# A change to a kernel

A Trainium2 kernel in raw Bass. Each change is traced through the code before it is run; then its result is given, and at the end why.

## The inputs

From the reference program:

~~~python
kernel_name = 'mk_gnn_ffn_d1_gnn_r8_6a5747'
~~~

The reference program's inputs, by name, type and shape:

~~~text
x: float32 [1250, 512]
src: int32 [41250]
dst: int32 [41250]
edge_attr_128: float32 [41250, 128]
L0_gnn_W1: float32 [512, 640]
L0_gnn_b1: float32 [512]
L0_gnn_W2: float32 [512, 512]
L0_gnn_b2: float32 [512]
L0_gnn_W_ih: float32 [1536, 512]
L0_gnn_W_hh: float32 [1536, 512]
L0_gnn_b_ih: float32 [1536]
L0_gnn_b_hh: float32 [1536]
L0_gnn_gamma: float32 [512]
L0_gnn_beta: float32 [512]
L0_gnn_run_mean: float32 [512]
L0_gnn_run_var: float32 [512]
L0_ffn_Wq: float32 [512, 512]
L0_ffn_Wgate: float32 [512, 4]
L0_ffn_Wk: float32 [512, 512]
L0_ffn_Wv: float32 [512, 512]
L0_ffn_Wb: float32 [512, 8]
L0_ffn_Wa: float32 [512, 8]
L0_ffn_A_log: float32 [8]
L0_ffn_dt_bias: float32 [8]
L0_ffn_Wg: float32 [512, 512]
L0_ffn_o_norm_weight: float32 [64]
L0_ffn_Wo: float32 [512, 512]
~~~

## The kernel

This version passes the check below. Parts that the changes do not touch are left out, as marked.

~~~python
from contextlib import ExitStack
import numpy as np
import concourse.bass as bass
from concourse import mybir
F32 = mybir.dt.float32
I32 = mybir.dt.int32
ALU = mybir.AluOpType
ACT = mybir.ActivationFunctionType
AX = mybir.AxisListType
RMAX = bass.bass_isa.ReduceOp.max
N = 1250
D = 512
KC = D // 128
TP = 128
NR = 1280
NT = NR // TP
# ... lines 17 to 29 left out
W = 32
NPAD = N + W
C = 32
NC = 40
NTOK = C * NC
assert NTOK == NR
TT = NTOK // 128
H = 8
DK = 64
X = 4
# ... lines 40 to 45 stand in the diff
LN_EPS = 1e-5
BN_EPS = 1e-5
MASKS = (("gt", 128), ("leb", 128), ("lebx", 128), ("bd", 128), ("s0", 128), ("s1", 128), ("le", C), ("eye", C),
         ("mask2", 2 * C), ("lt4", X * X))
MASK_COLS = sum(n for _, n in MASKS)
FIXED = MASK_COLS + 2 * H + 1 + KC * 20
# ... lines 52 to 60 left out
    def then(self, ins):
        self.did(ins)
        self.settle()
def build(nc, io):
    with ExitStack() as ctx:
# ... lines 66 to 69 left out
        psum = ctx.enter_context(nc.psum_tensor("psum", [128, 8, 512], F32))
        ident = sb("ident", [128, 128])
        xt = sb("xt", [TP, NT, D])
        ht = sb("ht", [128, NT, D])
        hT = sb("hT", [128, KC, NTOK])
# ... lines 75 to 110 left out
        f = carve([("kqT", 128, 4 * NC * 2 * C), ("wq", 128, KC * D), ("wv", 128, KC * D), ("wg", 128, KC * D),
                   ("wk", 128, KC * D), ("wo", 128, KC * D), ("dbuf", 128, 2720),
                   ("gw", 128, NC * 24), ("norms", 128, 2 * TT * H)])
        fixed = sb("fixed", [128, FIXED])
        at_ = 0
        for name, n in (*MASKS, ("alog", H), ("dtb", H), ("onorm", 1), ("wsm", KC * 20)):
            f[name] = fixed[:, at_:at_ + n]
            at_ += n
        gate = hT[:, :, :]
        kq = f["kqT"].rearrange("p (q t n) -> p q t n", q=2, t=TT)
        kqT = f["kqT"].rearrange("p (q c h i) -> p q c h i", q=2, c=NC, h=4)
        proj = {n: f[n].rearrange("p (k n) -> p k n", k=KC) for n in ("wq", "wk", "wv", "wg", "wo")}
        wsm = f["wsm"].rearrange("p (k n) -> p k n", k=KC)
        dbuf = f["dbuf"]
        wreg = arena[:, 4 * NC * 2 * C:4 * NC * 2 * C + 8192]
# ... lines 126 to 129 left out
        htf = ht[:, :, :].rearrange("p t n -> p (t n)")
        systems = [x[:, 0:QG * C * C].rearrange("p (q n i) -> p q n i", q=QG, n=C) for x in (accf, htf)]
        Prod = dbuf[:, 1440:1440 + QG * C * C // 4]
        KV_dram = nc.dram_tensor("KV_scratch", [4, NTOK, 256], F32, kind="Internal").ap()
        GW_dram = nc.dram_tensor("GW_scratch", [4, NTOK, 24], F32, kind="Internal").ap()
        L_dram = nc.dram_tensor("L_scratch", [NC * SG * 4, C * C], F32, kind="Internal").ap()
        X_dram = nc.dram_tensor("X_scratch", [NC * SG * 4, C * C], F32, kind="Internal").ap()
        G_dram = nc.dram_tensor("G_scratch", [4, NTOK, 128], F32, kind="Internal").ap()
        A_dram = nc.dram_tensor("A_scratch", [128, NC, SG * C], F32, kind="Internal").ap()
        P_dram = nc.dram_tensor("P_scratch", [NR, D], F32, kind="Internal").ap()
        def take(base, at, n):
            return base[:, at:at + n]
        rg = [x.rearrange("p (g i) -> p g i", g=SG) for x in (take(dbuf, 0, 256), take(accf, 5120, 256))]
        wd = [x.rearrange("p (e i) -> p e i", e=X) for x in (take(dbuf, 256, 128), take(accf, 5376, 128))]
        ex = [take(dbuf, 384 + 256 * q, 256).rearrange("p (g i) -> p g i", g=SG) for q in range(4)]
# ... lines 145 to 151 stand in the diff
        state = take(accf, 4096, 1024)
        qss = [take(accf, 5120 + 512 * q, 512) for q in range(2)]
        kvg = [take(wreg, 512 * q, 512).rearrange("p (c n) -> p c n", c=2) for q in range(2)]
        kqs = [take(wreg, 1024 + 256 * q, 256).rearrange("p (h q n) -> p h q n", h=4, q=2) for q in range(2)]
        resid, ksd, ups = (take(wreg, 1536 + 512 * k, 512) for k in range(3))
        usb = [take(wreg, 3072 + 512 * q, 512) for q in range(2)]
        sdec = take(wreg, 4352, 1024)
        qsum = [take(wreg, 5376 + 128 * q, 128) for q in range(2)]
        qtmp = take(wreg, 5632, 128)
# ... lines 161 to 163 left out
        gate_h = hT[:, :, :].rearrange("p k n -> p (k n)").rearrange("p (c n) -> p c n", c=NC)
        gate_c = hT[:, :, :].rearrange("p k n -> p (k n)").rearrange("p (t n) -> p t n", t=TT)
# ... lines 166 to 168 left out
        rt, at_ = {}, 256
        for name, shape in (("mx", [TT]), ("lg", [TT, X]), ("p", [TT, X]), ("gt", [TT, X, X]), ("eq", [TT, X, X])):
            n = int(np.prod(shape))
            v_ = dbuf[:, at_:at_ + n]
            rt[name] = v_ if len(shape) == 1 else v_.rearrange("p (t e) -> p t e", t=TT) if len(shape) == 2 else \
                v_.rearrange("p (t e g) -> p t e g", t=TT, e=X)
            at_ += n
        small = sb("small", [128, 5 * TT * H + H])
        for k, name in enumerate(("a", "b", "ax", "eb", "y")):
            rt[name] = small[:, k * 80:(k + 1) * 80].rearrange("p (t h) -> p t h", t=TT)
        rt["ea"] = small[:, 400:408]
# ... lines 180 to 185 stand in the diff
            "ea_in0", "ea_in1", "pre_mm", "pre_add", "acc_mm", "oh_ok", "sums_ok", "fold_mm", "acc_add",
            "relu_ok", "out_d", "gather_go", "wih_in", "whh_in", "vec_in",
# ... lines 188 to 194 stand in the diff
        block = ctx.enter_context(nc.Block())
        def passes(eng):
            eng.wait_ge(S["pass_ok"], 1)
            return eng.value_load(npass[0:1, 0:1], min_val=0, max_val=(N + W - 1) // W)
        @block.sync
        def _(sp):
# ... lines 201 to 216 left out
            for k, name in enumerate(("b_ih", "b_hh")):
                sp.dma_start(vec[:, k * 3 * D:(k + 1) * 3 * D], io[name].to_broadcast([TP, 3 * D])).then_inc(S["vec_in"], 16)
            for k, name in enumerate(("gamma", "beta", "run_mean", "run_var")):
                sp.dma_start(vec[:, (6 + k) * D:(7 + k) * D], io[name].to_broadcast([TP, D])).then_inc(S["vec_in"], 16)
            sp.dma_start(wsm, io["wsm"].rearrange("(k p) n -> p k n", p=128)).then_inc(S["wsm_in"], 16)
            sp.dma_start(fixed[:, 0:MASK_COLS], io["cst"]).then_inc(S["cst_in"], 16)
            for name, n in (("alog", H), ("dtb", H)):
                sp.dma_start(f[name], io[name].to_broadcast([128, n])).then_inc(S["cst_in"], 16)
            sp.dma_start(f["onorm"], io["onorm"]).then_inc(S["cst_in"], 16)
            sp.dma_start(proj["wk"], io["wk"].rearrange("(k p) n -> p k n", p=128)).then_inc(S["wk_in"], 16)
            sp.wait_ge(S["gate_mm"], NT)
            sp.dma_start(proj["wq"], io["wq"].rearrange("(k p) n -> p k n", p=128)).then_inc(S["wq_in"], 16)
            sp.wait_ge(S["x1_ok"], NT)
            for name in ("wv", "wg", "wo"):
                sp.dma_start(proj[name], io[name].rearrange("(k p) n -> p k n", p=128)).then_inc(S["wvg_in"], 16)
# ... lines 232 to 244 left out
            def four_in(n):
                hf, g = n // QG, n % QG
                for q in range(2):
                    sp.wait_ge(S[f"lt_st{q}"], 16 * (n + 1))
                sp.dma_start(systems[hf][:, g].rearrange("p n i -> p (n i)"), L_dram[n * 128:(n + 1) * 128, :]).then_inc(S[f"l_in{hf}"], 16)
            for t in range(TT):
                sp.wait_ge(S["kq_ok"], t + 1)
                sp.dma_start(by_head(KV_dram[:, :, 0:128], t), heads(kq[:, 0, t, :])).then_inc(S["kt_st"], 16)
            for p in range(NC // 2):
                q = p % 2
                sp.wait_ge(S["lt_ok"], 2 * p + 2)
                sp.dma_start(L_dram[p * 64:(p + 1) * 64, :].rearrange("(g h) (j i) -> (h j) g i", h=4, j=C),
                             lt2[q].rearrange("p (g i) -> p g i", g=2 * SG)).then_inc(S[f"lt_st{q}"], 16)
                if p % 2 == 1 and p >= 3:
                    four_in((p - 3) // 2)
                sp.wait_ge(S["at_ok"], 2 * p + 2)
                sp.dma_start(A_dram[:, 2 * p:2 * p + 2, :].rearrange("p c n -> p (c n)"), at2[q]).then_inc(S[f"at_st{q}"], 16)
# ... lines 262 to 265 left out
            def load_inverses(g, q):
                for h in range(4):
                    sp.dma_start(xbd[q][32 * h:32 * h + 32, :, :, 32 * (h % 2):32 * (h % 2) + 32].rearrange("p c g i -> p (c g) i"),
                                 X_dram[bass.ds(g * (2 * SG * 4), 2 * SG * 4), :].rearrange("(g h) (j i) -> h j g i", h=4, j=C)[h])\
# ... lines 270 to 279 left out
            for t in range(TT):
                sp.wait_ge(S["z_ok"], 2 * TT + 2 * t + 1)
                sp.dma_start(by_head(KV_dram[:, :, 128:256], t), heads(dbuf[:, (t % 2) * D:(t % 2 + 1) * D])).then_inc(S[f"v_st{t % 2}"], 16)
                sp.wait_ge(S["z_ok"], 2 * TT + 2 * t + 2)
# ... lines 284 to 289 left out
            for q in range(2):
                sp.wait_ge(S[f"v_st{q}"], 16 * TT // 2)
                sp.wait_ge(S[f"at_st{q}"], 16 * NC // 4)
# ... lines 293 to 313 left out
        def _(pool):
            st = Steps(pool, S["pool"])
            nc.gpsimd.iota(a["iota"].bitcast(I32), [[1, W]], base=0, channel_multiplier=0).then_inc(S["consts"], 1)
            st.then(nc.gpsimd.memset(ident[:, :], 0.0))
            nc.gpsimd.memset(a["ones"], 1.0).then_inc(S["consts"], 1)
            nc.gpsimd.affine_select(out=ident[:, :], in_=ident[:, :], compare_op=ALU.not_equal, fill=1.0, base=0,
# ... lines 320 to 334 left out
                    ).then_inc(landed[k % PGN], 16)
            pool.wait_ge(S["gw_in"], 16 * (TT + 4))
            for c in range(NC):
                if c >= 2:
                    pool.wait_ge(S["d_mm"], c - 1)
# ... lines 340 to 346 stand in the diff
            nc.gpsimd.memset(accf[:, 0:5120], 0.0).then_inc(S["zeros"], 1)
            def decay_state(c, hh):
                pool.wait_ge(S[f"s_ok{hh}"], c + 1)
                pool.sem_inc(S["gather_go"], 1)
                nc.gpsimd.tensor_tensor(sdec4[:, :, hh], state4[:, :, hh],
                                        GamC[:, :, bass.ds(c, 1), hh * X:(hh + 1) * X].rearrange("p s c n -> p s (c n)")[:, :, :, None]
                                        .to_broadcast([128, 2, X, DK]), ALU.mult).then_inc(S[f"sd_ok{hh}"], 1)
            def sum_queries(c, q, hh):
# ... lines 355 to 359 left out
                at_ = hh * 256
                nc.gpsimd.tensor_tensor(qtmp, qss[q][:, at_:at_ + 128], qss[q][:, at_ + 128:at_ + 256], ALU.add).then_inc(S["q_sum"], 1)
                pool.wait_ge(S["q_sum"], c * 4 + (2 * hh + 1))
                nc.gpsimd.tensor_tensor(qsum[q][:, hh * 64:hh * 64 + 64], qtmp[:, 0:64], qtmp[:, 64:128], ALU.add).then_inc(S["q_sum"], 1)
# ... lines 364 to 381 left out
        def _(act):
            act.dma_start(w1h, io["w1h_T"].rearrange("(k p) n -> p k n", p=128)).then_inc(S["w1_in"], 16)
            act.dma_start(a["b1"], io["b1"].to_broadcast([TP, D])).then_inc(S["w1_in"], 16)
# ... lines 385 to 388 left out
            def first_hidden_back(t):
                act.wait_ge(S["ln_T"], t + 1)
                nc.scalar.activation(hT[:, :, t * TP:(t + 1) * TP], psum[:, t % 2, :].rearrange("p (k n) -> p k n", k=KC), ACT.Copy)\
                    .then_inc(S["ln_hT"], 1)
            for t in range(NT):
                act.wait_ge(S["ln_mv"], t + 1)
                nc.scalar.activation(rstd[:, t:t + 1], rstd[:, t:t + 1], ACT.Sqrt).then_inc(S["ln_std"], 1)
# ... lines 396 to 415 left out
            for m_ in range(12):
                act.wait_ge(S["agg_mm"], m_ + 1)
                c_, b_ = m_ // 3, m_ % 3
                lo, hi = NR * b_ // 3, NR * (b_ + 1) // 3
                nc.scalar.activation(aggT[:, c_, lo:hi], psum[:, m_ % 8, 0:hi - lo], ACT.Copy).then_inc(S["agg_sb"], 1)
            act.wait_ge(S["bn_pre"], 1)
            nc.scalar.activation(vec[:, 9 * D:10 * D], vec[:, 9 * D:10 * D], ACT.Sqrt).then_inc(S["bn_std"], 1)
            def hidden_back(t):
                act.wait_ge(S["ln_T"], NT + t + 1)
                nc.scalar.activation(hT[:, :, t * TP:(t + 1) * TP],
                                     psum[:, 4 * (t % 2) + 3, 0:KC * TP].rearrange("p (k n) -> p k n", k=KC), ACT.Copy).then_inc(S["ln_hT"], 1)
            for t in range(NT):
# ... lines 428 to 433 left out
                act.wait_ge(S["ln_mv"], NT + t + 1)
                nc.scalar.activation(rstd[:, t:t + 1], rstd[:, t:t + 1], ACT.Sqrt).then_inc(S["ln_std"], 1)
            def routing_exp():
                act.wait_ge(S["cst_in"], 64)
                nc.scalar.activation(rt["ea"], f["alog"], ACT.Exp).then_inc(S["ab_ok"], 1)
                act.wait_ge(S["ab_pre"], 1)
                nc.scalar.activation(rt["p"], rt["lg"], ACT.Exp).then_inc(S["ab_ok"], 1)
# ... lines 441 to 465 stand in the diff
                if c >= 4:
                    act.wait_ge(S["at1_ok"], c - 3)
                nc.scalar.activation(ex[c % 4], psum[:, c % 2, 0:256].rearrange("p (g i) -> p g i", g=SG), ACT.Exp).then_inc(S["e_ok"], 1)
            def value(t):
                act.wait_ge(S["z_mm"], 2 * TT + 2 * t + 1)
                if t >= 2:
                    act.wait_ge(S[f"v_st{t % 2}"], 16 * (t // 2))
                nc.scalar.activation(dbuf[:, (t % 2) * D:(t % 2 + 1) * D], psum[:, VRING[2 * t % 4], :], ACT.Silu).then_inc(S["z_ok"], 1)
            def gate_value(t):
                act.wait_ge(S["z_mm"], 2 * TT + 2 * t + 2)
                nc.scalar.activation(gate[:, :, t * 128:(t + 1) * 128], psum[:, VRING[(2 * t + 1) % 4], :].rearrange("p (k n) -> p k n", k=KC),
                                     ACT.Silu).then_inc(S["z_ok"], 1)
            hidden_back(NT - 1)
            routing_exp()
# ... lines 480 to 493 stand in the diff
                    .then_inc(S["dec_ok"], 1)
            act.wait_ge(S["wvg_in"], 48)
            nc.scalar.activation(f["wo"], f["wo"], ACT.Copy, scale=f["onorm"]).then_inc(S["wo_ok"], 1)
            for t in range(TT):
                value(t)
                gate_value(t)
            act.wait_ge(S["zeros"], 1)
            def stage_keys(c, q):
                nc.scalar.activation(kqs[q], kqT[:, :, bass.ds(c, 1)].rearrange("p q c h i -> p (c h) q i"), ACT.Copy).then_inc(S["kqs"], 1)
# ... lines 503 to 544 left out
            for t in range(TT):
                act.wait_ge(S["cn_a"], t + 1)
                nc.scalar.activation(cstat[:, t, :], cstat[:, t, :], ACT.Sqrt).then_inc(S["cn_b"], 1)
# ... lines 548 to 551 left out
        def _(pe):
            pe.wait_ge(S["consts"], 3)
            def first_hidden_T(t):
# ... lines 555 to 557 left out
                for k in range(KC):
                    m = nc.tensor.transpose(psum[:, t % 2, k * TP:(k + 1) * TP], ht[:, t, k * 128:(k + 1) * 128], ident[:, :])
# ... lines 560 to 580 left out
            with pe.Fori(0, n + 1) as p:
# ... lines 582 to 589 left out
                def acc(u):
# ... lines 591 to 596 left out
                    for j in range(GB):
                        k = GB * u + j
                        nc.tensor.matmul(psum[W * j:W * j + W, 4, :], oh[:, b % 2, k - b * BODY, :], rl[:, k % RLN, :],
                                         start=(u % GT == 0), stop=(u == last), skip_group_check=True,
                                         tile_position=(0, W * j)).then_inc(S["acc_mm"], 1)
                def fold(b):
                    pe.wait_ge(S["acc_add"], p * G + (b * GB + 1))
                    pe.wait_ge(S["oh_ok"], p * (2 * NB) + (2 * b + 2))
                    nc.tensor.matmul(psum[:, 7, 0:GB * W], a["ones"], cnt[:, b % 2, :], start=True, stop=True, skip_group_check=True)
                    pe.wait_ge(S["sums_ok"], p * NB + (b + 2))
                    for c in range(KC):
                        m = nc.tensor.transpose(psum[:, 6, c * 128:(c + 1) * 128], a["sums"][:, c * 128:(c + 1) * 128], ident[:, :])
# ... lines 609 to 620 left out
            for m_ in range(12):
                c_, b_ = m_ // 3, m_ % 3
                lo, hi = NR * b_ // 3, NR * (b_ + 1) // 3
                if m_ >= 8:
                    pe.wait_ge(S["agg_sb"], m_ - 7)
                for k in range(KC):
                    nc.tensor.matmul(psum[:, m_ % 8, 0:hi - lo], w2[:, k, c_ * 128:(c_ + 1) * 128], accT[:, k, lo:hi],
                                     start=(k == 0), stop=False)
                nc.tensor.matmul(psum[:, m_ % 8, 0:hi - lo], rows[0:1, c_ * 128:(c_ + 1) * 128], accT[0:1, KC, lo:hi],
                                 start=False, stop=True).then_inc(S["agg_mm"], 1)
            def hidden_T(t):
                pe.wait_ge(S["ln_h"], NT + t + 1)
                for k in range(KC):
                    m = nc.tensor.transpose(psum[:, 4 * (t % 2) + 3, k * TP:(k + 1) * TP], ht[0:TP, t, k * 128:(k + 1) * 128],
                                            ident[0:TP, 0:TP])
# ... lines 636 to 638 left out
            for t in range(NT):
# ... lines 640 to 643 left out
                for g_ in range(3):
                    for k in range(KC):
                        m = nc.tensor.matmul(psum[0:TP, q + g_, :], aggT[:, k, rows_], wih[:, k, g_ * D:(g_ + 1) * D],
                                             start=(k == 0), stop=(g_ == 2 and k == KC - 1))
                    if g_ == 2 and t >= 2:
                        pe.wait_ge(S["ln_hT"], NT + t - 1)
                    for k in range(KC):
                        m = nc.tensor.matmul(psum[0:TP, q + g_ + (g_ == 2), :], hT[:, k, rows_], whh[:, k, g_ * D:(g_ + 1) * D],
                                             start=(g_ == 2 and k == 0), stop=(k == KC - 1))
# ... lines 653 to 659 stand in the diff
                    pe.wait_ge(S["z_ok"], m_ - 3)
                elif m_ == 3:
                    pe.wait_ge(S["gate_rd"], 3 * NT)
# ... lines 663 to 669 stand in the diff
                for k in range(KC):
                    m = nc.tensor.matmul(psum[:, 3, t * 20:(t + 1) * 20], hT[:, k, t * 128:(t + 1) * 128], wsm[:, k, :],
                                         start=(k == 0), stop=(k == KC - 1), skip_group_check=True)
                m.then_inc(S["sm_mm"], 1)
            def transpose_tile(q, t):
                m_ = q * TT + t
                pe.wait_ge(S["kq_ok"], m_ + 1)
                if m_ >= 2:
# ... lines 678 to 687 stand in the diff
                pe.wait_ge(S["rg_ok"], c + 1)
                if c >= 2:
                    pe.wait_ge(S["e_ok"], c - 1)
# ... lines 691 to 710 stand in the diff
            pe.wait_ge(S["ln_hT"], NT + NT - 1)
            for t in range(NT - 1):
                route(t)
            hidden_T(NT - 1)
            project(0, 0, "wk")
            pe.wait_ge(S["ln_hT"], NT + NT)
            route(NT - 1)
# ... lines 718 to 733 stand in the diff
            project(2 * TT + 1, 0, "wg")
            pe.wait_ge(S["e_ok"], NC)
            pe.wait_ge(S["at_ok"], NC)
            for k_, name in enumerate(("leb", "gt", "s0", "s1", "lebx")):
                nc.tensor.matmul(psum[:, DECAYS[k_], 0:NC * SG], f[name], gw[:, :, 0:SG], start=True, stop=True).then_inc(S["dec_mm"], 1)
# ... lines 739 to 741 left out
            pe.wait_ge(S["at_ok"], NC)
            pe.wait_ge(S["zeros"], 1)
            def from_state(c, q, hh):
# ... lines 745 to 748 left out
                for w_ in range(2):
                    for s_ in range(2):
                        for h2 in range(2):
                            at_ = 64 * s_ + 32 * (h2 ^ w_)
                            m = nc.tensor.matmul(psum[at_:at_ + 32, 4 * hh + w_, 0:256], kqs[q][64 * h2:64 * h2 + 64, 2 * hh + s_, 1 - w_, :],
                                                 state[64 * h2:64 * h2 + 64, (2 * s_ + hh) * 256:(2 * s_ + hh) * 256 + 256],
                                                 start=True, stop=True, skip_group_check=True, tile_position=(64 * h2, at_))
                    m.then_inc(S[f"ks_mm{hh}"], 1)
            def solve(c, r, i, hh, first):
# ... lines 758 to 763 left out
                for e in range(X):
                    g_ = hh * X + e
                    for s_ in range(2):
                        rows_ = slice(64 * s_, 64 * s_ + 64)
                        m = nc.tensor.matmul(psum[rows_, 4 * hh + 2, e * 64:(e + 1) * 64], xbd[r // 2][rows_, r % 2, g_, :], resid[rows_, g_ * 64:(g_ + 1) * 64],
                                             start=True, stop=True, skip_group_check=True)
                m.then_inc(S[f"u_mm{hh}"], 1)
            def add_to_state(c, r, i, hh):
# ... lines 772 to 776 left out
                for s_ in range(2):
                    for h2 in range(2):
                        rows_ = slice(64 * s_ + 32 * h2, 64 * s_ + 32 * h2 + 32)
                        m = nc.tensor.matmul(psum[64 * h2:64 * h2 + 64, 4 * hh + s_, 256:512], kvg[r // 2][rows_, r % 2, hh * 64:hh * 64 + 64],
                                             ups[rows_, hh * 256:hh * 256 + 256], start=True, stop=True, skip_group_check=True,
                                             tile_position=(64 * s_ + 32 * h2, 64 * h2))
                m.then_inc(S[f"su_mm{hh}"], 1)
            def attend(c, r, i, hh, first):
# ... lines 785 to 790 left out
                for e in range(X):
                    g_ = hh * X + e
                    for s_ in range(2):
                        rows_ = slice(64 * s_, 64 * s_ + 64)
                        m = nc.tensor.matmul(psum[rows_, 4 * hh + 3, 0:64], abd[r // 2][rows_, r % 2, g_, :], usb[r % 2][rows_, g_ * 64:(g_ + 1) * 64],
                                             start=(e == 0), stop=(e == X - 1), skip_group_check=True)
# ... lines 797 to 838 left out
        def _(v):
            st = Steps(v, S["dve"])
            def normalise(t):
                v.wait_ge(S["ln_std"], t + 1)
                st.then(nc.vector.reciprocal(rstd[:, t:t + 1], rstd[:, t:t + 1]))
                nc.vector.tensor_scalar(ht[:, t, :], xt[:, t, :], mv[:, t, 0:1], rstd[:, t:t + 1],
                                        ALU.subtract, ALU.mult).then_inc(S["ln_h"], 1)
            def node_product_out(t):
# ... lines 847 to 849 left out
                nc.vector.tensor_tensor(pw[:, t % 4, :], psum[:, 2 + t % 4, :], a["b1"], ALU.add).then_inc(S["P_sb"], 1)
            for t in range(NT):
# ... lines 852 to 854 left out
                nc.vector.tensor_scalar(rstd[:, t:t + 1], mv[:, t, 1:2], LN_EPS, None, ALU.add).then_inc(S["ln_mv"], 1)
# ... lines 856 to 891 left out
            with v.Fori(0, n + 1) as p:
# ... lines 893 to 903 left out
                def add(k):
# ... lines 905 to 910 left out
                def onehot(b):
# ... lines 912 to 918 left out
                    nc.vector.tensor_reduce(cnt[:, b % 2, :].rearrange("p (j w) -> p j w", j=GB),
                                            oh[:, b % 2, 0:nt, :].rearrange("p (t j) w -> p j w t", j=GB), AX.X, ALU.add).then_inc(S["oh_ok"], 1)
                def acc_add(b, j):
# ... lines 922 to 925 left out
                    nc.vector.tensor_tensor(accT[:, :, bass.ds(s, W)], accT[:, :, bass.ds(s, W)],
                                            psum[:, 6:8, :].rearrange("p b n -> p (b n)")[:, 0:(KC + 1) * 128]
                                            .rearrange("p (c n) -> p c n", c=KC + 1)[:, :, j * W:(j + 1) * W], ALU.add).then_inc(S["acc_add"], 1)
# ... lines 929 to 944 left out
            nc.vector.tensor_scalar(rvar, rvar, BN_EPS, None, ALU.add).then_inc(S["bn_pre"], 1)
# ... lines 946 to 951 left out
            for t in range(NT):
# ... lines 953 to 955 left out
                nc.vector.tensor_tensor(rz.rearrange("p (g n) -> p g n", g=2), psum[0:TP, q:q + 2, :],
                                        bias_rz.rearrange("p (g n) -> p g n", g=2), ALU.add).then_inc(S["rz_pre"], 1)
                nc.vector.tensor_tensor(hn, psum[0:TP, q + 3, :], bias_hn, ALU.add).then_inc(S["gate_rd"], 1)
                nc.vector.tensor_tensor(nn, psum[0:TP, q + 2, :], bias_in, ALU.add).then_inc(S["gate_rd"], 1)
                v.wait_ge(S["rz"], t + 1)
                v.wait_ge(S["gate_rd"], 3 * t + 2)
                nc.vector.tensor_tensor(hn, hn, rz[:, 0:D], ALU.mult).then_inc(S["gate_rd"], 1)
                v.wait_ge(S["gate_rd"], 3 * t + 3)
                nc.vector.tensor_tensor(nn, nn, hn, ALU.add).then_inc(S["n_pre"], 1)
                v.wait_ge(S["n_ok"], t + 1)
                st.then(nc.vector.tensor_tensor(new, ht[0:TP, t, :], nn, ALU.subtract))
                st.then(nc.vector.tensor_tensor(new, new, rz[:, D:2 * D], ALU.mult))
                st.then(nc.vector.tensor_tensor(new, new, nn, ALU.add))
                st.then(nc.vector.tensor_tensor(new, new, gamma, ALU.mult))
                st.then(nc.vector.tensor_tensor(new, new, beta, ALU.add))
                st.then(nc.vector.tensor_tensor(new, new, ht[0:TP, t, :], ALU.add))
                nc.vector.tensor_tensor(xt[:, t, :], xt[:, t, :], new, ALU.add).then_inc(S["x1_ok"], 1)
# ... lines 973 to 975 left out
                nc.vector.tensor_scalar(rstd[:, t:t + 1], mv[:, t, 1:2], LN_EPS, None, ALU.add).then_inc(S["ln_mv"], 1)
                v.wait_ge(S["ln_std"], NT + t + 1)
                st.then(nc.vector.reciprocal(rstd[:, t:t + 1], rstd[:, t:t + 1]))
                nc.vector.tensor_scalar(ht[0:TP, t, :], xt[:, t, :], mv[:, t, 0:1], rstd[:, t:t + 1],
                                        ALU.subtract, ALU.mult).then_inc(S["ln_h"], 1)
            def routing():
# ... lines 982 to 984 left out
                def over(x, *shape):
                    return x.to_broadcast([128, *shape])
                st.then(nc.vector.tensor_reduce(rt["mx"], sm[:, :, 16:20], AX.X, ALU.max))
                nc.vector.tensor_tensor(rt["lg"], sm[:, :, 16:20], over(rt["mx"][:, :, None], TT, X), ALU.subtract).then_inc(S["ab_pre"], 1)
                st.then(nc.vector.tensor_tensor(rt["a"], sm[:, :, 0:8], over(f["dtb"][:, None, :], TT, H), ALU.add))
                st.then(nc.vector.tensor_scalar(rt["t1"], rt["a"], -1.0, None, ALU.mult))
                nc.vector.tensor_tensor(rt["ax"], rt["a"], rt["t1"], ALU.max).then_inc(S["ab_pre"], 1)
                nc.vector.tensor_copy(rt["b"], sm[:, :, 8:16]).then_inc(S["ab_pre"], 1)
                v.wait_ge(S["ab_ok"], 2)
                p_ = rt["p"]
                st.then(nc.vector.tensor_reduce(rt["mx"], p_, AX.X, ALU.add))
                st.then(nc.vector.reciprocal(rt["mx"], rt["mx"]))
                st.then(nc.vector.tensor_tensor(p_, p_, over(rt["mx"][:, :, None], TT, X), ALU.mult))
# ... lines 998 to 1000 left out
                st.then(nc.vector.tensor_tensor(rt["eq"], rt["eq"], over(f["lt4"].rearrange("p (a b) -> p a b", a=X)[:, None], TT, X, X), ALU.mult))
                st.then(nc.vector.tensor_tensor(rt["gt"], rt["gt"], rt["eq"], ALU.add))
                st.then(nc.vector.tensor_reduce(rt["lg"], rt["gt"], AX.X, ALU.add))
                st.then(nc.vector.tensor_scalar(rt["lg"], rt["lg"], 2.0, None, ALU.is_lt))
                st.then(nc.vector.tensor_tensor(p_, p_, rt["lg"], ALU.mult))
                st.then(nc.vector.tensor_reduce(rt["mx"], p_, AX.X, ALU.add))
                st.then(nc.vector.reciprocal(rt["mx"], rt["mx"]))
                st.then(nc.vector.tensor_tensor(p_, p_, over(rt["mx"][:, :, None], TT, X), ALU.mult))
                st.then(nc.vector.tensor_scalar(rt["lg"], p_, 0.0, None, ALU.is_gt))
                v.wait_ge(S["ab_ok"], 4)
                st.then(nc.vector.tensor_scalar(rt["eb"], rt["eb"], 1.0, None, ALU.add))
                st.then(nc.vector.reciprocal(rt["eb"], rt["eb"]))
                st.then(nc.vector.tensor_scalar(rt["t1"], rt["y"], 2.0, None, ALU.add))
                st.then(nc.vector.reciprocal(rt["t1"], rt["t1"]))
                st.then(nc.vector.tensor_tensor(rt["y"], rt["y"], rt["t1"], ALU.mult))
                st.then(nc.vector.tensor_tensor(rt["t1"], rt["y"], rt["y"], ALU.mult))
                st.then(nc.vector.tensor_scalar(rt["ax"], rt["t1"], 2.0 / (2 * LOG_TERMS - 1), None, ALU.mult))
                for k in range(LOG_TERMS - 2, -1, -1):
                    st.then(nc.vector.tensor_scalar(rt["ax"], rt["ax"], 2.0 / (2 * k + 1), None, ALU.add))
                    st.then(nc.vector.tensor_tensor(rt["ax"], rt["ax"], rt["t1"] if k else rt["y"], ALU.mult))
                st.then(nc.vector.tensor_scalar(rt["a"], rt["a"], 0.0, None, ALU.max))
                st.then(nc.vector.tensor_tensor(rt["a"], rt["a"], rt["ax"], ALU.add))
                st.then(nc.vector.tensor_tensor(rt["a"], rt["a"], over(rt["ea"][:, None, :], TT, H), ALU.mult))
                st.then(nc.vector.tensor_scalar(rt["a"], rt["a"], -1.0, G_FLOOR, ALU.mult, ALU.max))
                for h in range(4):
                    m4 = over(rt["lg"][:, :, None, :], TT, 2, X)
                    for q, val in ((0, rt["a"]), (1, rt["eb"])):
                        nc.vector.tensor_tensor(gwt[:, :, h, q, :, :], over(val[:, :, 2 * h:2 * h + 2][:, :, :, None], TT, 2, X),
                                                m4, ALU.mult).then_inc(S["gw_ok"], 1)
                    nc.vector.tensor_copy(gwt[:, :, h, 2, :, :], over(p_[:, :, None, :], TT, 2, X)).then_inc(S["gw_ok"], 1)
            def head_sums(q, t):
# ... lines 1032 to 1051 stand in the diff
                v.wait_ge(S["e_ok"], c + 1)
# ... lines 1053 to 1064 stand in the diff
                if c:
                    attention(c - 1)
                if c + 1 < NC:
                    weighted_decay(c + 1)
                if c >= 4:
                    v.wait_ge(S[f"lt_st{c // 2 % 2}"], 16 * (c // 4))
                v.wait_ge(S["eb_ok"], c + 1)
                v.wait_ge(S["kk_rd"], c + 1)
                nc.vector.tensor_tensor(four(of_chunk(lt2, c)), four(ex[c % 4]), kkm[c % 2][:, :, 1, :][:, :, None, :].to_broadcast([128, 2, X, C]),
                                        ALU.mult).then_inc(S["lt_ok"], 1)
                nc.vector.tensor_tensor(four(at1[c % 2]), four(ex[c % 4]), kkm[c % 2][:, :, 0, :][:, :, None, :].to_broadcast([128, 2, X, C]),
                                        ALU.mult).then_inc(S["at1_ok"], 1)
            def inverses(hf):
                XT = systems[hf]
                v.wait_ge(S[f"l_in{hf}"], 16 * QG)
                st.then(nc.vector.memset(XT.rearrange("p q n i -> p q (n i)")[:, :, ::C + 1], 1.0))
                for j in range(1, C - 1):
                    left = C - 1 - j
                    pr = Prod[:, 0:QG * j * left].rearrange("p (q n i) -> p q n i", q=QG, n=j)
                    st.then(nc.vector.tensor_tensor(pr, XT[:, :, j, j + 1:C][:, :, None, :].to_broadcast([128, QG, j, left]),
                                                    XT[:, :, 0:j, j][:, :, :, None].to_broadcast([128, QG, j, left]), ALU.mult))
                    ins = nc.vector.tensor_tensor(XT[:, :, 0:j, j + 1:C], XT[:, :, 0:j, j + 1:C], pr, ALU.add)
                    if j < C - 2:
                        st.then(ins)
# ... lines 1089 to 1103 stand in the diff
            st.did(nc.vector.tensor_tensor(bDC, bDC, gw[:, :, 8:16], ALU.mult))
            nc.vector.tensor_tensor(wGam, wGam, gw[:, :, 16:24], ALU.mult).then_inc(S["wgam_ok"], 1)
            inverses(1)
            v.wait_ge(S["zeros"], 1)
            for hh in range(2):
                v.sem_inc(S[f"s_ok{hh}"], 1)
# ... lines 1110 to 1114 left out
            def per_system(x, c, hh):
                return x[:, bass.ds(c, 1), hh * X:(hh + 1) * X].rearrange("p c n -> p (c n)")[:, :, None].to_broadcast([128, X, DK])
            def residual(c, r, i, hh):
                v.wait_ge(S[f"ks_mm{hh}"], c * 2 + 1)
                nc.vector.tensor_tensor(half(ksd, hh), bank(0, hh), per_system(Gam, c, hh), ALU.mult).then_inc(S["dve2"], 1)
                v.wait_ge(S[f"kv_in{r // 2}"], i * 64 + 64)
                v.wait_ge(S["dve2"], c * 2 + (base4 + hh + 1))
                nc.vector.tensor_tensor(half(resid, hh), kvg[r // 2][:, r % 2, 128 + hh * DK:128 + (hh + 1) * DK][:, None, :].to_broadcast([128, X, DK]),
                                        half(ksd, hh), ALU.subtract).then_inc(S[f"r_ok{hh}"], 1)
            def update(c, hh):
                v.wait_ge(S[f"u_mm{hh}"], c + 1)
                nc.vector.tensor_tensor(half(ups, hh), bank(2, hh), per_system(bDC, c, hh), ALU.mult).then_inc(S[f"up_ok{hh}"], 1)
            def new_state(c, hh):
                v.wait_ge(S[f"su_mm{hh}"], c + 1)
                v.wait_ge(S[f"sd_ok{hh}"], c + 1)
                nc.vector.tensor_tensor(state4[:, :, hh].rearrange("p s e v -> p s (e v)"), sdec4[:, :, hh].rearrange("p s e v -> p s (e v)"),
                                        psum[:, 4 * hh:4 * hh + 2, 256:512], ALU.add).then_inc(S[f"s_ok{hh}"], 1)
            def output(c, q, hh):
                v.wait_ge(S[f"o_mm{hh}"], c + 1)
                v.wait_ge(S["q_sum"], c * 4 + (2 * hh + 2))
                nc.vector.tensor_tensor(core_c[:, bass.ds(c, 1), hh * 64:(hh + 1) * 64].rearrange("p c n -> p (c n)"), psum[:, 4 * hh + 3, 0:64], qsum[q][:, hh * 64:(hh + 1) * 64], ALU.add)\
# ... lines 1136 to 1157 left out
            def squares(t):
# ... lines 1159 to 1161 left out
                st.then(nc.vector.tensor_tensor(sqb, core[:, t, :], core[:, t, :], ALU.mult))
                st.then(nc.vector.tensor_reduce(cstat[:, t, :], sqb.rearrange("p (h v) -> p h v", h=H), AX.X, ALU.add))
                nc.vector.tensor_scalar(cstat[:, t, :], cstat[:, t, :], 1.0 / DK, 1e-5, ALU.mult, ALU.add).then_inc(S["cn_a"], 1)
            def add_output(t):
                v.wait_ge(S["out_mm"], t + 1)
                nc.vector.tensor_tensor(xt[:, t, :], xt[:, t, :], psum[0:TP, 3 + t % 2, :], ALU.add).then_inc(S["out_ok"], 1)
# ... lines 1168 to 1170 left out
            for t in range(TT):
# ... lines 1172 to 1177 left out
                nc.vector.tensor_tensor(core[:, t, :], core[:, t, :], gate_c[:, t, :], ALU.mult).then_inc(S["core_ok"], 1)
# ... lines 1179 to 1182 left out
def _constants():
# ... lines 1184 to 1187 left out
    h2 = p // 64
# ... lines 1189 to 1237 left out
        return c(np.take(w.reshape(shape), order, axis=axis).reshape(w.shape))
# ... lines 1239 to 1253 left out
~~~

## The check

Each version is built for the chip and then run in the instruction-level simulator with its race detector on. The run must end, and the outputs must be finite and agree with the reference within bounds. A version can fail by a data race, a semaphore race, a deadlock, NaN or inf, wrong values, a read of memory that it has not written, or a refusal by the build. The simulator fills memory that was never written with NaN and refuses most reads of bytes that still belong to an earlier tile.

## Change 1, to the kernel above

~~~diff
--- before.py
+++ after.py
@@ -40,6 +40,9 @@
 SG = 2 * X
 TB = 4
 TBW = NTOK // TB
+EARLY = 5
+LATER = {2 + 4 * k: EARLY + 1 + k for k in range(4)}
+LATE_ROOT = 15
 QG = 5
 LOG_TERMS = 10
 G_FLOOR = -200.0
@@ -145,7 +148,7 @@
         sq = [take(dbuf, 1440 + 512 * q, 512) for q in range(2)]
         at1 = [take(accf, 5504 + 256 * q, 256).rearrange("p (g i) -> p g i", g=SG) for q in range(2)]
         kkm = [take(accf, 6016 + 128 * q, 128).rearrange("p (h q i) -> p h q i", h=2, q=2) for q in range(2)]
-        lt2, at2 = ([take(f["wq"], 1024 * k + 512 * q, 512) for q in range(2)] for k in range(2))
+        lt2, at2 = ([take(f["wk"], 1024 * k + 512 * q, 512) for q in range(2)] for k in range(2))
         def of_chunk(pair, c):
             return pair[c // 2 % 2][:, c % 2 * 256:c % 2 * 256 + 256].rearrange("p (g i) -> p g i", g=SG)
         xbd, abd = ([take(accf, 2048 * k + 1024 * q, 1024).rearrange("p (c g i) -> p c g i", c=2, g=SG) for q in range(2)] for k in range(2))
@@ -180,6 +183,7 @@
         rt["t1"] = sb("t1", [128, TT, H])[:, :, :]
         gwt = accf[:, 3072:3072 + TT * 96].rearrange("p (t h q g e) -> p t h q g e", t=TT, h=4, q=3, g=2)
         norms = f["norms"].rearrange("p (q t h) -> p q t h", q=2, t=TT)
+        NORMS = (norms[:, 0], norms[:, 1, 0:EARLY], norms[:, 1, EARLY:TT])
         S = {n: sem(n) for n in (
             *(f"tok_in{k}" for k in range(NT)), "w1_in", "ids_in", "consts", "dve", "pool", "ln_mv", "ln_std", "ln_h", "ln_T", "ln_hT",
             "P_mm", "P_sb", *(f"P_out{k}" for k in range(4)), "spans", "base_ok", "pass_ok",
@@ -188,7 +192,7 @@
             "agg_mm", "agg_sb", "gate_mm", "gate_rd", "rz_pre", "rz", "n_pre", "n_ok", "x1_ok",
             "wsm_in", "wk_in", "wq_in", "wvg_in", "cst_in", "z_mm", "z_ok", "sq_ok", "sq_rd", "kq_ok", "kqT_mm", "kqT_ok", "kt_st",
             "sm_mm", "ab_pre", "ab_ok", "gw_ok", "gw_in", "v_st0", "v_st1", "wo_ok",
-            "dec_mm", "dec_ok", "rg_ok", "wd_ok", "kk_mm", "w_mm", "kk_rd", "at1_ok", "d_mm", "e_ok", "eb_ok", "lt_ok", "at_ok", "lt_st0", "lt_st1", "at_st0", "at_st1",
+            "dec_mm", "dec_ok", "rg_ok", "wd_ok", "kk_mm", "kk_rd", "at1_ok", "d_mm", "e_ok", "eb_ok", "lt_ok", "at_ok", "lt_st0", "lt_st1", "at_st0", "at_st1",
             "l_in0", "l_in1", "x_ok", "x_st", "x_in0", "x_in1", "kv_in0", "kv_in1", "a_in0", "a_in1", "kqs", "q_sum", "wgam_ok", *(f"{x}{hh}" for x in ("ks_mm", "qs_ok", "r_ok", "u_mm", "u_ok", "up_ok", "su_mm", "sd_ok", "s_ok", "o_mm") for hh in range(2)),
             "o_ok0", "o_ok1", "g_st", "g_in", "cn_a", "cn_b", "core_ok", "cT_mm", "cT_ok", "out_mm", "out_ok", "out_st0", "zeros", "dve2", "bn_std", "bn_pre")}
         landed = [sem(f"landed{k}") for k in range(PGN)]
@@ -340,7 +344,7 @@
                 nc.gpsimd.tensor_tensor(rg[c % 2], gw[:, c, 0:SG][:, :, None].to_broadcast([128, SG, C]),
                                         f["le"][:, None, :].to_broadcast([128, SG, C]), ALU.mult).then_inc(S["rg_ok"], 1)
                 if c >= 2:
-                    pool.wait_ge(S["w_mm"], c - 1)
+                    pool.wait_ge(S["kk_mm"], c - 1)
                 nc.gpsimd.tensor_tensor(wd[c % 2], gw[:, c, 16:16 + X][:, :, None].to_broadcast([128, X, C]),
                                         f["eye"][:, None, :].to_broadcast([128, X, C]), ALU.mult).then_inc(S["wd_ok"], 1)
             pool.wait_ge(S["x_st"], 16)
@@ -441,25 +445,29 @@
                 act.wait_ge(S["ab_pre"], 3)
                 nc.scalar.activation(rt["eb"], rt["b"], ACT.Exp, scale=-1.0).then_inc(S["ab_ok"], 1)
                 nc.scalar.activation(rt["y"], rt["ax"], ACT.Exp, scale=-1.0).then_inc(S["ab_ok"], 1)
-            RING, VRING, DECAYS = (0, 1, 2, 4), (5, 6, 0, 1), (0, 1, 2, 4, 3)
+            RING, VRING, DECAYS, KWB = (0, 1, 2, 4), (5, 6, 0, 1), (0, 1, 2, 4, 3), (2, 4, 3)
+            def proj_bank(m_):
+                return RING[m_ % 4] if m_ < TT + EARLY else 6 + m_ % 2
+            def transpose_bank(m_):
+                return 5 if m_ >= TT + EARLY else (5, 3)[m_ % 2]
             def silu(q, t):
                 m_ = q * TT + t
                 act.wait_ge(S["z_mm"], m_ + 1)
                 tile = ht[:, t, :] if q else kq[:, 0, t, :]
-                nc.scalar.activation(tile, psum[:, RING[m_ % 4], :], ACT.Silu).then_inc(S["z_ok"], 1)
+                nc.scalar.activation(tile, psum[:, proj_bank(m_), :], ACT.Silu).then_inc(S["z_ok"], 1)
                 if m_ >= 2:
                     act.wait_ge(S["sq_rd"], m_ - 1)
                 act.wait_ge(S["z_ok"], m_ + 1)
                 nc.scalar.activation(sq[t % 2], tile, ACT.Square).then_inc(S["sq_ok"], 1)
-            def roots(q):
-                act.wait_ge(S["ln_mv"], 2 * NT + q + 1)
-                nc.scalar.activation(norms[:, q], norms[:, q], ACT.Sqrt).then_inc(S["ln_std"], 1)
+            def roots(part):
+                act.wait_ge(S["ln_mv"], 2 * NT + part + 1)
+                nc.scalar.activation(NORMS[part], NORMS[part], ACT.Sqrt).then_inc(S["ln_std"], 1)
             def transposed(q, t):
                 m_ = q * TT + t
                 act.wait_ge(S["kqT_mm"], m_ + 1)
-                if q and t == 0:
+                if q:
                     act.wait_ge(S["kt_st"], 16 * TT)
-                nc.scalar.activation(kqT[:, 1 - q, 4 * t:4 * t + 4], psum[:, 5 + m_ % 2, :].rearrange("p (h c i) -> p c h i", h=4, c=4),
+                nc.scalar.activation(kqT[:, 1 - q, 4 * t:4 * t + 4], psum[:, transpose_bank(m_), :].rearrange("p (h c i) -> p c h i", h=4, c=4),
                                      ACT.Copy).then_inc(S["kqT_ok"], 1)
             def decay(c):
                 act.wait_ge(S["d_mm"], c + 1)
@@ -480,14 +488,25 @@
             for t in range(TT):
                 silu(0, t)
             roots(0)
-            for t in range(TT):
+            for t in range(EARLY):
                 silu(1, t)
-                transposed(0, t)
+                transposed(0, 2 * t)
+                transposed(0, 2 * t + 1)
             roots(1)
-            for t in range(TT):
+            silu(1, EARLY)
+            for t in range(EARLY):
                 transposed(1, t)
             for c in range(NC):
                 decay(c)
+                if c in LATER:
+                    silu(1, LATER[c])
+                if c == LATE_ROOT:
+                    roots(2)
+                    for t in range(EARLY, TT):
+                        transposed(1, t)
+            for q in range(2):
+                act.wait_ge(S[f"lt_st{q}"], 16 * NC // 4)
+                act.wait_ge(S[f"at_st{q}"], 16 * NC // 4)
             act.wait_ge(S["dec_mm"], 5)
             for k_, dst_ in enumerate((Gam, bDC, GamC[:, 0], GamC[:, 1], wGam)):
                 nc.scalar.activation(dst_, psum[:, DECAYS[k_], 0:NC * SG].rearrange("p (c n) -> p c n", c=NC), ACT.Exp)\
@@ -653,7 +672,11 @@
                 m.then_inc(S["gate_mm"], 1)
                 if t:
                     hidden_T(t - 1)
-            RING, VRING, DECAYS = (0, 1, 2, 4), (5, 6, 0, 1), (0, 1, 2, 4, 3)
+            RING, VRING, DECAYS, KWB = (0, 1, 2, 4), (5, 6, 0, 1), (0, 1, 2, 4, 3), (2, 4, 3)
+            def proj_bank(m_):
+                return RING[m_ % 4] if m_ < TT + EARLY else 6 + m_ % 2
+            def transpose_bank(m_):
+                return 5 if m_ >= TT + EARLY else (5, 3)[m_ % 2]
             def project(m_, t, w):
                 n = m_ - 2 * TT
                 if m_ >= 4 and not 0 <= n < 4:
@@ -663,7 +686,7 @@
                 elif n >= 2:
                     pe.wait_ge(S["dec_ok"], 5)
                 for k in range(KC):
-                    m = nc.tensor.matmul(psum[:, VRING[n % 4] if n >= 0 else RING[m_ % 4], :], hT[:, k, t * 128:(t + 1) * 128], proj[w][:, k, :],
+                    m = nc.tensor.matmul(psum[:, VRING[n % 4] if n >= 0 else proj_bank(m_), :], hT[:, k, t * 128:(t + 1) * 128], proj[w][:, k, :],
                                          start=(k == 0), stop=(k == KC - 1))
                 m.then_inc(S["z_mm"], 1)
             def route(t):
@@ -678,10 +701,10 @@
                     pe.wait_ge(S["kqT_ok"], m_ - 1)
                 for hp in range(4):
                     if q:
-                        m = nc.tensor.transpose(psum[:, 5 + m_ % 2, hp * 128:(hp + 1) * 128], ht[:, t, hp * 128:(hp + 1) * 128], ident[:, :])
+                        m = nc.tensor.transpose(psum[:, transpose_bank(m_), hp * 128:(hp + 1) * 128], ht[:, t, hp * 128:(hp + 1) * 128], ident[:, :])
                     for h2 in range(0 if q else 2):
                         at_ = (2 * (hp % 2) + h2) * 128 + hp // 2 * 64
-                        m = nc.tensor.matmul(psum[64 * h2:64 * h2 + 64, 5 + m_ % 2, hp * 128:(hp + 1) * 128], kq[:, 0, t, at_:at_ + 64], ident[:, :],
+                        m = nc.tensor.matmul(psum[64 * h2:64 * h2 + 64, transpose_bank(m_), hp * 128:(hp + 1) * 128], kq[:, 0, t, at_:at_ + 64], ident[:, :],
                                              start=True, stop=True, skip_group_check=True, tile_position=(0, 64 * h2))
                 m.then_inc(S["kqT_mm"], 1)
             def system(c):
@@ -691,20 +714,22 @@
                 nc.tensor.matmul(psum[:, c % 2, 0:256], f["gt"], rg[c % 2].rearrange("p g i -> p (g i)"), start=True, stop=True,
                                  skip_group_check=True).then_inc(S["d_mm"], 1)
                 pe.wait_ge(S["kqT_ok"], TT + c // 4 + 1)
-                if c >= 2:
-                    pe.wait_ge(S["kk_rd"], c - 1)
+                if c >= 3:
+                    pe.wait_ge(S["at_ok"], c - 2)
                 for hp in range(4):
                     hh, s_ = hp // 2, hp % 2
                     for h2 in range(2):
                         part, at_ = slice(64 * h2, 64 * h2 + 64), 64 * s_ + 32 * h2
-                        m = nc.tensor.matmul(psum[at_:at_ + 32, (2, 4)[c % 2], hh * 64:hh * 64 + 64], kqT[part, 1, c, hp, :], kqT[part, :, c, hp, :],
-                                             start=True, stop=True, skip_group_check=True, tile_position=(64 * h2, at_))
-                m.then_inc(S["kk_mm"], 1)
+                        nc.tensor.matmul(psum[at_:at_ + 32, KWB[c % 3], hh * 64:hh * 64 + 64], kqT[part, 1, c, hp, :], kqT[part, :, c, hp, :],
+                                         start=True, stop=True, skip_group_check=True, tile_position=(64 * h2, at_))
                 pe.wait_ge(S["wd_ok"], c + 1)
-                if c >= 2:
-                    pe.wait_ge(S["at_ok"], c - 1)
-                nc.tensor.matmul(psum[:, (3, 7)[c % 2], 0:128], f["bd"], wd[c % 2].rearrange("p e i -> p (e i)"), start=True, stop=True,
-                                 skip_group_check=True).then_inc(S["w_mm"], 1)
+                nc.tensor.matmul(psum[:, KWB[c % 3], 128:256], f["bd"], wd[c % 2].rearrange("p e i -> p (e i)"), start=True, stop=True,
+                                 skip_group_check=True).then_inc(S["kk_mm"], 1)
+            def query_part(t, k):
+                m = nc.tensor.matmul(psum[:, proj_bank(TT + t), :], hT[:, k, t * 128:(t + 1) * 128], proj["wq"][:, k, :],
+                                     start=(k == 0), stop=(k == KC - 1), skip_group_check=True)
+                if k == KC - 1:
+                    m.then_inc(S["z_mm"], 1)
             pe.wait_ge(S["wk_in"], 16)
             pe.wait_ge(S["gate_rd"], 3 * (NT - 1))
             pe.wait_ge(S["wsm_in"], 16)
@@ -718,16 +743,29 @@
             for t in range(1, TT):
                 project(t, t, "wk")
             pe.wait_ge(S["wq_in"], 16)
-            for t in range(TT):
+            for t in range(EARLY):
                 project(TT + t, t, "wq")
-                transpose_tile(0, t)
-            for t in range(TT):
+                for u in (2 * t, 2 * t + 1):
+                    if u == 1:
+                        pe.wait_ge(S["ab_pre"], 3)
+                    transpose_tile(0, u)
+            for k in range(KC):
+                query_part(EARLY, k)
+            for t in range(EARLY):
                 transpose_tile(1, t)
             pe.wait_ge(S["gw_in"], 16 * (TT + 4))
-            pe.wait_ge(S["ab_pre"], 3)
-            pe.wait_ge(S["z_ok"], 2 * TT)
+            pe.wait_ge(S["z_ok"], TT + EARLY)
             for c in range(NC):
                 system(c)
+                n = c - 1
+                if 0 <= n < 4 * (TT - EARLY - 1):
+                    t = EARLY + 1 + n // 4
+                    if n % 4 == 0 and t >= EARLY + 2:
+                        pe.wait_ge(S["z_ok"], TT + t - 1)
+                    query_part(t, n % 4)
+                if c == LATE_ROOT + 2:
+                    for t in range(EARLY, TT):
+                        transpose_tile(1, t)
             pe.wait_ge(S["wvg_in"], 48)
             pe.wait_ge(S["kqT_ok"], 2 * TT)
             project(2 * TT, 0, "wv")
@@ -1032,20 +1070,22 @@
                 v.wait_ge(S["sq_ok"], q * TT + t + 1)
                 nc.vector.tensor_reduce(norms[:, q, t, :], sq[t % 2].rearrange("p (h k) -> p h k", h=H), AX.X, ALU.add)\
                     .then_inc(S["sq_rd"], 1)
-            def norms_in(q):
-                v.wait_ge(S["sq_rd"], q * TT + TT)
-                nc.vector.tensor_scalar(norms[:, q], norms[:, q], 1e-6, float(DK) if q else 1.0, ALU.add, ALU.mult).then_inc(S["ln_mv"], 1)
-                v.wait_ge(S["ln_std"], 2 * NT + q + 1)
-                st.then(nc.vector.reciprocal(norms[:, q], norms[:, q]))
+            def norms_in(part):
+                v.wait_ge(S["sq_rd"], (TT, TT + EARLY, 2 * TT)[part])
+                nc.vector.tensor_scalar(NORMS[part], NORMS[part], 1e-6, float(DK) if part else 1.0, ALU.add, ALU.mult).then_inc(S["ln_mv"], 1)
+            def norms_out(part):
+                v.wait_ge(S["ln_std"], 2 * NT + part + 1)
+                st.then(nc.vector.reciprocal(NORMS[part], NORMS[part]))
             def normalise_heads(q, t):
                 by_head = (ht[:, t, :] if q else kq[:, 0, t, :]).rearrange("p (h k) -> p h k", h=H)
                 nc.vector.tensor_tensor(by_head, by_head, norms[:, q, t, :][:, :, None].to_broadcast([128, H, DK]), ALU.mult)\
                     .then_inc(S["kq_ok"], 1)
             def four(x):
                 return x.rearrange("p (h e) i -> p h e i", h=2)
+            KWB = (2, 4, 3)
             def masked(c):
                 v.wait_ge(S["kk_mm"], c + 1)
-                nc.vector.tensor_tensor(kkm[c % 2], psum[:, (2, 4)[c % 2], 0:128].rearrange("p (h q i) -> p h q i", h=2, q=2),
+                nc.vector.tensor_tensor(kkm[c % 2], psum[:, KWB[c % 3], 0:128].rearrange("p (h q i) -> p h q i", h=2, q=2),
                                         f["mask2"].rearrange("p (q i) -> p q i", q=2)[:, None].to_broadcast([128, 2, 2, C]),
                                         ALU.mult).then_inc(S["kk_rd"], 1)
             def weighted_decay(c):
@@ -1053,12 +1093,12 @@
                 nc.vector.tensor_tensor(ex[c % 4], ex[c % 4], gw[:, c, 8:16][:, :, None].to_broadcast([128, SG, C]), ALU.mult)\
                     .then_inc(S["eb_ok"], 1)
             def attention(c):
-                v.wait_ge(S["w_mm"], c + 1)
+                v.wait_ge(S["kk_mm"], c + 1)
                 if c >= 4:
                     v.wait_ge(S[f"at_st{c // 2 % 2}"], 16 * (c // 4))
                 v.wait_ge(S["at1_ok"], c + 1)
                 nc.vector.tensor_tensor(four(of_chunk(at2, c)), four(at1[c % 2]),
-                                        psum[:, (3, 7)[c % 2], 0:128].rearrange("p (e i) -> p e i", e=X)[:, None].to_broadcast([128, 2, X, C]),
+                                        psum[:, KWB[c % 3], 128:256].rearrange("p (e i) -> p e i", e=X)[:, None].to_broadcast([128, 2, X, C]),
                                         ALU.mult).then_inc(S["at_ok"], 1)
             def system(c):
                 masked(c)
@@ -1089,15 +1129,25 @@
                     else:
                         ins.then_inc(S["x_ok"], 1)
             routing()
-            for q in range(2):
-                for t in range(TT):
+            for part, (q, tiles_) in enumerate(((0, range(TT)), (1, range(EARLY)))):
+                for t in tiles_:
                     head_sums(q, t)
-                norms_in(q)
-                for t in range(TT):
+                norms_in(part)
+                norms_out(part)
+                for t in tiles_:
                     normalise_heads(q, t)
+            head_sums(1, EARLY)
             weighted_decay(0)
             for c in range(NC):
                 system(c)
+                if c in LATER:
+                    head_sums(1, LATER[c])
+                if c == LATE_ROOT:
+                    norms_in(2)
+                if c == LATE_ROOT + 1:
+                    norms_out(2)
+                    for t in range(EARLY, TT):
+                        normalise_heads(1, t)
             attention(NC - 1)
             inverses(0)
             v.wait_ge(S["dec_ok"], 5)
~~~

### Trace

1. The diff, in order.
   - Constants: EARLY=5, LATER={2:6, 6:7, 10:8, 14:9}, LATE_ROOT=15.
   - `lt2`/`at2` move from `wq` to `wk` (2048 columns, all used).
   - NORMS has three parts: keys, query tiles 0..4, query tiles 5..9.
   - `w_mm` is gone. Pool's `wd` wait and the DVE's attention wait use `kk_mm`.
   - ACT: `proj_bank` (RING, or 6/7 from m_=15), `transpose_bank` (5/3, then 5), `roots(part)`, late `silu`, `roots(2)` and late transposes inside the decay loop, and waits on `lt_st`/`at_st` after it.
   - PE: same bank functions. Key product and weight product share bank KWB[c%3] = 2,4,3, under one `kk_mm`. `query_part` is spread over the chunks, with late transposes at c=17.
   - DVE: norms split into `norms_in`/`norms_out`. Late head sums, norms and `normalise_heads` sit in the chunk loop.

2. Is `wk` dead when `lt2` is first written? DVE chunk 0 runs `masked(0)` behind `kk_mm` >= 1, and that matmul follows `project(9, 9, "wk")` on PE. The Trainium skill's tensor-engine page says matmuls start and complete in program order, so every read of `wk` is over. `wq`, still read by `query_part`, no longer overlaps them.

3. Transpose bank 3 also holds `sm`. PE waits `ab_pre` >= 3 before u=1, the first tile in bank 3. The third increment is the copy of `sm[:, :, 8:16]`, the last `sm` read of that printed stretch. The reads of 16:20 and 0:8 precede it on DVE and are settled or counted by the same semaphore. Closed.

4. Projection banks 6 and 7: m_=15 uses bank 7. `hidden_T(9)` wrote bank 7, and `pe.wait_ge(S["ln_hT"], NT + NT)` covers its read. Bank 6 last held gate data, covered by `gate_rd` 3*NT at m_=3. For m_=17 (bank 7), `z_ok` >= 16 means m_=15 was read. m_=18 and m_=19 wait 17 and 18 likewise. Closed.

5. KWB banks. Chunks 0 and 1 write banks 2 and 4, last used by m_=14 and m_=11; `z_ok` >= 15 covers both. Chunk 2 writes bank 3, last used by transpose 13. The `kqT_ok` wait there is only 11, but `e_ok` >= 1 is also waited. `decay(0)` follows all of ACT's early `transposed` calls on a strict FIFO, so the earlier bank 3 read is finished. Chunk c>=3 waits `at_ok` >= c-2, which is attention(c-3), issued after masked(c-3). Both products precede the single `kk_mm`, so DVE does not read the bank between them. Each matmul of the two products has its own start and stop, so cleared bits lose nothing.

6. Does the early phase progress? ACT does silu(1,t), then two `transposed`; PE does project(10+t), then two transposes. silu(1,4) needs `sq_rd` >= 13, from head_sums(1,2), which DVE reaches after `normalise_heads(0, ...)`. `roots(1)` needs `ln_mv` >= 22; DVE gives it after `sq_rd` 15. silu(1,5) needs `z_mm` 16 from query_part(5), and `sq_rd` 14. All are available.

7. First late projection. ACT finishes decay(2) (`e_ok`=3), then silu(1,6) waits `z_mm` >= 17. PE issues query_part(6,3) after system(4), which needs `e_ok` >= 3, `at_ok` >= 2 and `kqT_ok` >= 12. `at_ok`=2 comes from attention(1) in DVE system(2), placed before weighted_decay(3), which then blocks on `e_ok` >= 4. The silu itself needs only `sq_rd` >= 15 (m_-1), already met by head_sums(1,4). So silu(1,6) ends, decay(3) runs and DVE goes on. The shape is tight but live.

8. Middle and last late projections. silu(1,7) after decay(6) needs `z_mm` 18 from PE chunk 8, which wants `e_ok` >= 7 and `at_ok` >= 6 (attention(5) in DVE system(6)), and `sq_rd` >= 16 (head_sums(1,5)). silu(1,9) after decay(14) needs `z_mm` 20 from PE chunk 16 (`e_ok` >= 15, met by decay(14); `at_ok` >= 14, from attention(13) in DVE system(14)), and `sq_rd` >= 18 from head_sums(1,7) after system(10). Live.

9. Does roots(2) meet its producer? ACT at c=15: `decay(c)` brings `e_ok` to 16. Then `roots(2)` executes `act.wait_ge(S["ln_mv"], 2 * NT + part + 1)`, that is `ln_mv` >= 23. Before this `ln_mv` holds 20 from the two LN passes, plus 1 from norms_in(0) and 1 from norms_in(1): 22. The 23rd increment is norms_in(2).

10. On DVE, norms_in(2) sits after `system(c)` for c=15. That call runs masked(15), attention(14), then `if c + 1 < NC: weighted_decay(c + 1)`. weighted_decay(16) starts with `v.wait_ge(S["e_ok"], c + 1)`, value 17. `e_ok` rises once per decay, confirmed by PE's `pe.wait_ge(S["e_ok"], NC)` for NC chunks. The 17th increment is decay(16), which ACT issues after roots(2). ACT waits for norms_in(2); norms_in(2) is behind weighted_decay(16); weighted_decay(16) waits for decay(16); decay(16) is behind roots(2). This is a cycle.

11. Can another increment break it? The late silu calls raise `z_ok` and `sq_ok`, head sums raise `sq_rd`, and later norm work uses `cn_a`/`cn_b`. No printed line gives `ln_mv` or `e_ok` an extra step. Each engine executes its waits in program order. Step 7 escaped because silu(1,6) did not wait for anything behind weighted_decay(3); roots(2) does.

12. Remaining place: late transposes 15..19 all use bank 5, while `transpose_tile` waits `kqT_ok` >= m_-1. For m_=15 the value 14 is low, but system(17) already waited `kqT_ok` >= 15, so tile 14 has been evacuated. For m_=16 the wait is 15, which says nothing of ACT's read of tile 15. Its `kq_ok` wait of 17 comes from DVE and does not order that read either. PE could overwrite bank 5 during or before the read: a real race. Yet m_=15 needs `kq_ok` >= 16, which comes from normalise_heads(1,5) after norms_out(2), behind the cycle, so m_=16 never runs.

13. Late `ht` use against `four_in`: the half in `ht` is loaded from n=5, at p=13, behind `lt_ok` >= 28. That is after the tiles' transposes in DVE and PE order. The reuse of `wq` by other views comes after the loop. No earlier fault found.

14. Weighing: the bank 5 race lies downstream of a wait that is never met. The ACT/DVE cycle at chunk 15 holds on every schedule and comes first. The forecast is a hang: ACT at `ln_mv` >= 23, DVE at `e_ok` >= 17.

Verdict before the run: it deadlocks (chance of passing: 2 in 100).

### Result

The version deadlocked.

~~~text
DeadlockException: Deadlock detected!
simulate(): machine quiescent with 19 timeline(s) still parked — deadlock:
  core 0 I-13899: parked on SemWait { wait: SyncWait { sync_type: semaphore, id: 182, ant_name: Some("e_ok"), wait_mode: sem_ge_imm, wait_value: Some(17), wait_reg: None }, receive_overhead_ns: 7 }
  core 0 I-3018: parked on SemWait { wait: SyncWait { sync_type: semaphore, id: 181, ant_name: Some("d_mm"), wait_mode: sem_ge_imm, wait_value: Some(19), wait_reg: None }, receive_overhead_ns: 35 }
  core 0 I-304: parked on SemWait { wait: SyncWait { sync_type: semaphore, id: 184, ant_name: Some("lt_ok"), wait_mode: sem_ge_imm, wait_value: Some(16), wait_reg: None }, receive_overhead_ns: 0 }
[cut]
~~~

## Trying a fix

Steps 9 and 10 found this cycle: `e_ok` >= 17 is `weighted_decay(16)`; `d_mm` >= 19 (Pool) and `lt_ok` >= 16 (SP) follow from it; the message is cut. Norms must end before chunk 15. Step 12's bank 5 race needs a full `kqT_ok` count.

~~~diff
--- before.py
+++ after.py
@@ -699,5 +699,5 @@
                 pe.wait_ge(S["kq_ok"], m_ + 1)
                 if m_ >= 2:
-                    pe.wait_ge(S["kqT_ok"], m_ - 1)
+                    pe.wait_ge(S["kqT_ok"], m_ if m_ >= TT + EARLY else m_ - 1)
                 for hp in range(4):
                     if q:
@@ -1143,7 +1143,6 @@
                 if c in LATER:
                     head_sums(1, LATER[c])
-                if c == LATE_ROOT:
+                if c == LATE_ROOT - 1:
                     norms_in(2)
-                if c == LATE_ROOT + 1:
                     norms_out(2)
                     for t in range(EARLY, TT):
~~~

After `head_sums(1, 9)` the DVE raises `ln_mv` to 23, so `roots(2)` runs behind `decay(15)`. PE chunk 17 needs only `e_ok` 16 and `at_ok` 15, which arrive before `weighted_decay(16)` blocks; its transposes find `kq_ok` 16 to 20, so ACT reaches `decay(16)`. Bank 5 then alternates between PE and ACT. The remaining risk is memory in left-out lines that the move to `wk` overlaps, since the deadlock hid everything later. Chance of passing: 85 in 100.

The patched version passed the check.

The run confirms that the build ends with right values and no reported race; it did not run on a chip. The patch cures the fault. It gives up the chunk of work between `norms_in(2)` and `norms_out(2)`. The `kqT_ok` hunk is not proven alone. "Norms must end" is too strong: ACT's root and transposes could move later. For "needs only", PE chunk 17 also waits for `rg_ok`, `wd_ok` and `kqT_ok`.

## Why change 1 failed

The rule comes from the code: each stream executes its waits in order, so a wait must not need an increment that its own stream issues later. Before the change all roots and transposes stood ahead of ACT's decay loop, and all norms ahead of the DVE's chunk loop. For the bank, tiles used to alternate as `5 + m_ % 2`, which made a count one tile behind enough.

A chip would hang as well, since the semaphores can never reach those values.

The trace in hindsight. The forecast was right. Steps 9 and 10 decided it.

Step 8 is false in "head_sums(1,7) after system(10)": `LATER` has 6:7, so it follows `system(6)`; the count 18 stands.

Step 5's "so the earlier bank 3 read is finished" infers completion from a strict FIFO queue. The patched run kept those lines and reported no race there, but it did not run on a chip. Step 13 on reuse of `wq` rests on left-out lines.

Step 12's race on bank 5 is sound on paper. The failing run stopped before it, and the patched version carries the fuller wait, so no run shows the race itself.

The trace did not name a second cycle. ACT's `transposed(1, 5)` stood before `decay(16)`, while `norms_out(2)` followed DVE `system(16)`, which needs `e_ok` 18. Moving `norms_in(2)` alone would have left it; the patched version moves `norms_out(2)` and `normalise_heads` too.

To carry over. When work is threaded into loops on two engines that run ahead of each other, list for each inserted wait the producer's place in its own loop, including look-ahead calls such as `weighted_decay(c + 1)`, and check that it does not need anything that the waiter issues after that wait, on this trip or a later one.
